# A change to a kernel

A Trainium2 kernel in Tile for eight cores. Each change is traced through the code before it is run; then its result is given, and at the end why.

## The inputs

From the reference program:

~~~python
kernel_name = 'mk_macaron_d2_jaxref_r4_6ea76e'
~~~

The reference program's inputs, by name, type and shape, before any split over the cores:

~~~text
L0_attn_x: bfloat16 [8, 1024, 256]
L0_attn_w_qkv: bfloat16 [256, 768]
L0_attn_w_out: bfloat16 [256, 256]
L0_attn_b_out: bfloat16 [256]
L0_ffn_Wr: bfloat16 [256, 8]
L0_ffn_br: bfloat16 [8]
L0_ffn_W_up: bfloat16 [4, 256, 682]
L0_ffn_b_up: bfloat16 [4, 682]
L0_ffn_W_down: bfloat16 [8, 682, 256]
L0_ffn_b_down: bfloat16 [8, 256]
L1_attn_ln_gamma: bfloat16 [256]
L1_attn_ln_beta: bfloat16 [256]
L1_attn_in_proj_w: bfloat16 [1024, 256]
L1_attn_conv_w: bfloat16 [512, 1, 4]
L1_attn_conv_b: bfloat16 [512]
L1_attn_x_proj_w: bfloat16 [96, 512]
L1_attn_dt_proj_w: bfloat16 [512, 64]
L1_attn_dt_proj_b: bfloat16 [512]
L1_attn_A_log: bfloat16 [512, 16]
L1_attn_D: bfloat16 [512]
L1_attn_out_proj_w: bfloat16 [256, 512]
L1_ffn_W_r: bfloat16 [256, 256]
L1_ffn_W_k: bfloat16 [256, 256]
L1_ffn_W_v: bfloat16 [256, 256]
L1_ffn_mu_r: bfloat16 [256]
L1_ffn_mu_k: bfloat16 [256]
~~~

## The kernel

This version passes the check below. Parts that the changes do not touch are left out, as marked.

~~~python
import concourse.bass as bass
from concourse import mybir
from concourse.masks import make_identity
from concourse.kernels.custom_comms.mesh import tile_mesh_allgather_device, tile_mesh_alltoall_device
F = mybir.dt.float32
B = mybir.dt.bfloat16
ALU = mybir.AluOpType
ACT = mybir.ActivationFunctionType
AX = mybir.AxisListType
GROUPS = [list(range(8))]
NT, D, E, FF = 8, 256, 8, 682
BIG = 3.0e38
LIMIT = 3600.0
FT, BT = 52.0, 24.0
KF = [128, 128, 128, 128, 128, 42]
def input_shard_spec():
    return {"L0_attn_x": (("core_a", "core_b", "hbm"), None, None)}
def run(gen):
    for _ in gen:
        pass
class Stream:
    def __init__(self, gen, total):
        self.gen, self.total, self.t, self.done = gen, total, 0.0, False
    def step(self):
        try:
            self.t += next(self.gen)
        except StopIteration:
            self.done = True
def weave(*streams, until=None):
    while True:
        live = [s for s in streams if not s.done]
        if not live or (until is not None and until.done):
            return
        min(live, key=lambda s: s.t / s.total).step()
class K:
    def __init__(self, tc, ins, outs, pools):
        self.tc, self.nc, self.ins, self.outs = tc, tc.nc, ins, outs
        self.cp, self.wp, self.ps, self.dp = pools
    def const(self, shape, dt, name):
        return self.cp.tile(shape, dt, name=name, tag=name)
    def work(self, shape, dt, tag, bufs=2):
        return self.wp.tile(shape, dt, name=tag, tag=tag, bufs=bufs)
    def pconst(self, shape, dt, name):
        return self.pp.tile(shape, dt, name=name, tag=name, bufs=1)
    def pwork(self, shape, dt, tag, bufs=2):
        return self.pp.tile(shape, dt, name=tag, tag=tag, bufs=bufs)
    def mm(self, shape=(128, 512), dt=F, tag="mm"):
        return self.ps.tile(list(shape), dt, name=tag, tag=tag, bufs=2)
    def ring(self, pool, *tags, bufs=1):
        n = [0]
        def alloc(shape=(128, 512), dt=F):
            n[0] += 1
            t = tags[n[0] % len(tags)]
            return pool.tile(list(shape), dt, name=t, tag=t, bufs=bufs)
        return alloc
# ... lines 56 to 68 left out
        self.ident = c([128, 128], B, "ident")
        make_identity(nc, self.ident[:])
        self.ones = c([128, 128], B, "ones")
# ... lines 72 to 103 left out
    def setup_late(self):
# ... lines 105 to 113 left out
        self.bo = pc([1, 2, D], B, "bo")
        nc.sync.dma_start(self.bo[:], ins["L0_attn_b_out"][:].unsqueeze(0).unsqueeze(0).to_broadcast([1, 2, D]))
        self.wnat = {}
        for nm, key, nb in (("L1_ffn_W_r", "wr", 2), ("L1_ffn_W_k", "wk", 2), ("L1_ffn_W_v", "wv", 2), ("L1_attn_in_proj_w", "win", 8)):
# ... lines 118 to 134 left out
        nc.gpsimd.memset(self.mask[:], BIG)
        nc.gpsimd.affine_select(self.mask[:], self.mask[:], pattern=[[1, 128]], compare_op=ALU.is_ge, fill=0.0, base=0, channel_multiplier=-1)
        self.mask2 = pc([128, 128], F, "cmask2")
        nc.gpsimd.memset(self.mask2[:], BIG)
        nc.gpsimd.affine_select(self.mask2[:], self.mask2[:], pattern=[[-1, 128]], compare_op=ALU.is_ge, fill=-BIG, base=0, channel_multiplier=1)
        self.nsel = pc([128, 4, 16], B, "nsel")
        nc.gpsimd.memset(self.nsel[:], 0.0)
# ... lines 142 to 144 left out
    def make_grid(self):
        nc = self.nc
        self.grid = self.const([128, 6, 15], F, "grid")
        g0 = self.grid[:, 0, :]
        nc.gpsimd.iota(g0, [[1, 15]], base=1, channel_multiplier=0, allow_small_or_imprecise_dtypes=True)
        for r in range(5, -1, -1):
            nc.vector.tensor_scalar(self.grid[:, r, :], g0, 16.0 ** -(r + 1), None, ALU.mult)
    def make_vec(self):
        nc = self.nc
        p = self.mm((128, 128), B)
        nc.tensor.transpose(p[:, 0:24], self.stage[0:24, :], self.ident[0:24, 0:24])
        self.bup = self.const([128, 24], F, "bup")
        nc.vector.tensor_copy(self.bup[:], p[:, 0:24])
    def make_vec_late(self):
        nc = self.nc
        p = self.mm((128, 128), B)
        nc.tensor.transpose(p[:, 0:44], self.stage2[0:44, :], self.ident[0:44, 0:44])
        self.vec = self.const([128, 44], F, "vec")
        nc.vector.tensor_copy(self.vec[:], p[:, 0:44])
    def v(self, nm, i):
        r = self.vrow[nm] + i
        return self.vec[:, r:r + 1]
    def setup_attn(self):
        nc, c = self.nc, self.pconst
        self.wq = c([128, 2, 16, 32], B, "wq")
        self.wk = c([128, 2, 16, 32], B, "wk")
        for w, o, s in ((self.wq, 0, 0.25), (self.wk, 256, 1.0)):
            nc.gpsimd.memset(w[:], 0.0)
            for k in range(2):
                nc.vector.tensor_scalar(w[:, k, :, 0:16], self.wqkv[:, k, o:o + 256].rearrange("p (h i) -> p h i", i=16), s, None, ALU.mult)
        self.V = c([128, NT, 16, 17], B, "V")
        nc.gpsimd.memset(self.V[:, :, :, 16:17], 1.0)
        self.kq = {}
    def tpose(self, dst, srcs, scale=None, eng="v"):
        nc = self.nc
        p = self.mm((128, 512), B)
        off, n = 0, srcs[0].shape[1]
        for s in srcs:
            m = s.shape[0]
            nc.tensor.transpose(p[0:n, off:off + m], s, self.ident[0:m, 0:m])
            off += m
        if scale is None:
            nc.vector.tensor_copy(dst, p[0:n, 0:off])
        else:
            for d_, sc in zip(dst, scale):
                nc.vector.tensor_scalar(d_, p[0:n, 0:off], sc, None, ALU.mult)
    def setup_l1(self):
        nc, c = self.nc, self.const
        om = c([128, 4], F, "om")
        r = self.vrow["L1_ffn_mu_r"]
        nc.vector.tensor_scalar(om[:], self.vec[:, r:r + 4], -1.0, 1.0, ALU.mult, ALU.add)
        self.rk = {}
        for key, o in (("wr", 0), ("wk", 2)):
            cur, prv = c([128, 2, D], B, key + "T"), c([128, 2, D], B, key + "Tp")
            for k in range(2):
                self.tpose((cur[:, k, :], prv[:, k, :]), [self.wnat[key][:, b, 128 * k:128 * k + 128] for b in range(2)],
                           scale=(self.vec[:, r + o + k:r + o + k + 1], om[:, o + k:o + k + 1]))
                yield 1.0
            self.rk[key] = (cur, prv)
        self.wvT = c([128, 2, D], B, "wvT")
        for k in range(2):
            self.tpose((self.wvT[:, k, :],), [self.wnat["wv"][:, b, 128 * k:128 * k + 128] for b in range(2)], scale=(0.25,))
            yield 0.6
        cw = c([128, 4, 4], F, "cw")
        nc.vector.tensor_copy(cw[:], self.convw[:])
        self.WcT = []
        for tap in range(4):
            t = c([128, 2, 512], B, f"WcT{tap}")
            sc = self.pwork([128, 4, D], B, "convs", 1)
            for b in range(4):
                nc.gpsimd.tensor_scalar(sc[:, b, :], self.wnat["win"][:, b, :], cw[:, b, tap:tap + 1], 1.0, ALU.mult, ALU.mult)
            yield 0.5
            for k in range(2):
                self.tpose(t[:, k, :], [sc[:, b, 128 * k:128 * k + 128] for b in range(4)])
                yield 0.6
            self.WcT.append(t)
        self.WzT = c([128, 2, 512], B, "WzT")
        for k in range(2):
            self.tpose(self.WzT[:, k, :], [self.wnat["win"][:, 4 + b, 128 * k:128 * k + 128] for b in range(4)])
            yield 0.6
        self.xpT = c([128, 4, 96], B, "xpT")
        for b in range(4):
            self.tpose(self.xpT[:, b, :], [self.wnat["xp"][:, 128 * b:128 * b + 128]])
            yield 0.6
# ... lines 229 to 236 left out
        nc.scalar.activation(self.A[:], self.alog[:], ACT.Exp)
        nc.vector.tensor_scalar(self.A[:], self.A[:], -1.0, None, ALU.mult)
        self.diagD = []
        for b in range(4):
            t = c([128, 128], B, f"diagD{b}")
            nc.vector.tensor_scalar(t[:], self.ident[:], self.v("L1_attn_D", b), None, ALU.mult)
            self.diagD.append(t)
    def stats(self, x, eps=1e-5):
        nc, n = self.nc, x.shape[1]
        mv = self.work([128, 4, 2], F, "mv", 6)
        sts = []
        for i in range(n):
            st = self.work([128, 6], F, "bnst", 4)
            nc.vector.bn_stats(st[:], x[:, i, :])
            sts.append(st)
        for i in range(n):
            nc.vector.bn_aggr(mv[:, i, :], sts[i][:])
        return mv, self.rsqrt(mv[:, 0:n, 1], eps)
    def rsqrt(self, var, eps):
        nc, n = self.nc, var.shape[1]
        ve = self.work([128, 4], F, "ve", 6)
        nc.gpsimd.tensor_scalar(ve[:, 0:n], var, 1.0, eps, ALU.mult, ALU.add)
        rs = self.work([128, 4], F, "rs", 6)
        nc.gpsimd.tensor_tensor(rs[:, 0:n], ve[:, 0:n], self.mhalf[:, 0:n], ALU.pow)
        return rs
    def normT(self, x, dst, ps, evac="v", lag=1.0):
        nc, n = self.nc, x.shape[1]
        mv, rs = self.stats(x)
        yield lag
        xn = self.work([128, 4, D], B, "xn", 3)
        for i in range(n):
            nc.vector.tensor_scalar(xn[:, i, :], x[:, i, :], mv[:, i, 0:1], rs[:, i:i + 1], ALU.subtract, ALU.mult)
        yield 1.0
        yield from self.tposeN(xn, dst, n, ps, evac)
    def tposeN(self, xn, dst, n, ps, evac="v"):
        nc = self.nc
        per = 2 if n <= 2 else 1
        for q in range(0, 2, per):
            p = ps((128, per, 128 * n), B)
            for k in range(per):
                for i in range(n):
                    nc.tensor.transpose(p[:, k, 128 * i:128 * i + 128], xn[:, i, 128 * (q + k):128 * (q + k) + 128], self.ident[:])
            if evac[q % len(evac)] == "a":
                nc.scalar.activation(dst[:, q:q + per, :], p[:], ACT.Copy)
            else:
                nc.vector.tensor_copy(dst[:, q:q + per, :], p[:])
            yield 1.0
    def scores(self, x, S, t0, xnT, ps, evac="av"):
# ... lines 285 to 290 left out
        lg = self.work([128, n, E], F, "slog")
        nc.vector.tensor_tensor(lg[:], p[:], self.br[:].unsqueeze(1).to_broadcast([128, n, E]), ALU.add)
        yield 1.0
        m = self.work([128, n], F, "smax")
# ... lines 295 to 302 left out
        rc = self.work([128, n], F, "srec")
# ... lines 304 to 306 left out
    def up(self, xnT, c, g, f, mid, ps):
# ... lines 308 to 313 left out
        else:
            t = self.mid5[g] if f == 5 else self.mp.tile([128, 512], B, name=f"mid{g}{f}", tag=f"mid{g}{f}", bufs=1)
# ... lines 316 to 319 left out
    def down_psum(self, t, g, mid, ps):
        nc = self.nc
        c, i = divmod(t, 4)
        p = ps()
        for f in range(6):
            nc.tensor.matmul(p[:], mid[c, g, f][:, 128 * i:128 * i + 128], self.Wd[:, 2 * g:2 * g + 2, f, :], start=(f == 0), stop=(f == 5))
            if f == 2:
                yield 0.8
        self.pd = p
    def Ytile(self):
        return self.pwork([128, E, D], B, "Yexp", self.ybufs)
    def down_store(self, Y, t, g, mid, ps, eng="a"):
        nc = self.nc
        yield from self.down_psum(t, g, mid, ps)
        p = self.pd
        dst = Y[:, 2 * g:2 * g + 2, :].rearrange("p e d -> p (e d)")
        if eng == "a":
            nc.scalar.activation(dst, p[:], ACT.Copy)
        else:
            nc.vector.tensor_copy(dst, p[:])
    def moe_early(self, xnT, mid, Y, ts, pu, pd):
        for g in range(5):
            for f in range(6):
                if g < 4:
                    self.up(xnT, 0, g, f, mid, pu)
                    yield 0.6
                if g > 0 and f % 2 == 1 and f // 2 < len(ts):
                    yield from self.down_store(Y[ts[f // 2]], ts[f // 2], g - 1, mid, pd)
                    yield 0.8
    def moe_up1(self, xnT, mid, pu):
        for g in range(4):
            for f in range(6):
                self.up(xnT, 1, g, f, mid, pu)
                yield 0.6
    def combine(self, t, Y, G, x, xo, ps, gated=False, engs="vvavpvap"):
        nc = self.nc
        if not gated:
            dg = self.work([128, E, 128], B, "dg", 2)
            for e in range(E):
                g = G[:, t, e:e + 1]
                if engs[e] == "p":
                    nc.gpsimd.tensor_scalar(dg[:, e, :], self.ident[:], g, 1.0, ALU.mult, ALU.mult)
                elif engs[e] == "a":
                    nc.scalar.activation(dg[:, e, :], self.ident[:], ACT.Copy, scale=g)
                else:
                    nc.vector.tensor_scalar(dg[:, e, :], self.ident[:], g, None, ALU.mult)
            yield 1.0
        p = ps((128, 256))
        for e in range(E):
            nc.tensor.matmul(p[:], self.ident[:] if gated else dg[:, e, :], Y[:, e, :], start=(e == 0), stop=(e == E - 1))
        yield 1.0
        nc.vector.tensor_tensor(xo, x, p[:], ALU.add)
    def down_gate(self, t, mid, G, x, xo, ps):
        nc = self.nc
        for g in range(4):
            yield from self.down_psum(t, g, mid, ps)
            p = self.pd
            for e in range(2):
                nc.vector.scalar_tensor_tensor(xo, p[:, 256 * e:256 * e + 256], G[:, t, 2 * g + e:2 * g + e + 1],
                                               x if g + e == 0 else xo, ALU.mult, ALU.add)
            yield 0.8
    def down_gated(self, Y, t, mid, G, ps):
        nc = self.nc
        for g in range(4):
            yield from self.down_psum(t, g, mid, ps)
            p = self.pd
            for e in range(2):
                nc.scalar.activation(Y[:, 2 * g + e, :], p[:, 256 * e:256 * e + 256], ACT.Copy, scale=G[:, t, 2 * g + e:2 * g + e + 1])
            yield 0.8
    def route(self, S, ps, out):
        nc, tc = self.nc, self.tc
        mine = self.work([128, E, NT], F, "a2a_in", 2)
        nc.vector.tensor_copy(mine[:], S[:].rearrange("p t e -> p e t"))
        sc = self.work([128, 8, NT], F, "a2a_out", 2)
        tile_mesh_alltoall_device(tc, sc[:], mine[:], replica_groups=GROUPS)
        s = sc[:].rearrange("p r t -> p (r t)")
        lo = self.work([128, 1], F, "lo", 2)
        nc.vector.memset(lo[:], 0.0)
        yield 2.6
        for r in range(6):
            cmp = self.work([128, 15, 64], B, "cmp", 1)
            nc.vector.scalar_tensor_tensor(cmp[:], s.unsqueeze(1).to_broadcast([128, 15, 64]), lo[:, 0:1],
                                           self.grid[:, r, :].unsqueeze(2).to_broadcast([128, 15, 64]), ALU.subtract, ALU.is_ge)
            cnt = self.work([128, 15], B, "cnt", 2)
            with nc.allow_low_precision("counts up to 64 are exact in bf16"):
                nc.vector.tensor_reduce(cnt[:], cmp[:], AX.X, ALU.add)
            yield 2.4
            p = ps((128, 15))
            nc.tensor.matmul(p[:], self.ones[:], cnt[:], start=True, stop=True)
            ge = self.work([128, 15], F, "ge", 2)
            j = self.work([128, 1], F, "jj", 2)
            nc.vector.tensor_scalar(ge[:], p[:], 1023.5, None, ALU.is_ge, ALU.add, accum_out=j[:])
            lo2 = self.work([128, 1], F, "lo", 2)
            nc.vector.scalar_tensor_tensor(lo2[:], j[:], 16.0 ** -(r + 1), lo[:], ALU.mult, ALU.add)
            lo = lo2
            yield 0.9
        thr = self.work([128, 8, 1], F, "thr", 2)
        tile_mesh_allgather_device(tc, thr[:], lo[:], "R p f -> S p R f", replica_groups=GROUPS)
        yield 1.2
        m = self.work([128, NT, E], F, "gmask", 2)
        nc.vector.tensor_tensor(m[:], S[:], thr[:].rearrange("p e o -> p (o e)").unsqueeze(1).to_broadcast([128, NT, E]), ALU.is_ge)
        G = self.work([128, NT, E], F, "G", 2)
        nc.vector.scalar_tensor_tensor(G[:], m[:], 0.5, S[:], ALU.mult, ALU.mult)
        out.append(G)
        yield 0.3
    def qkv(self, x, b, ps):
        nc = self.nc
        xnT = self.pwork([128, 2, 256], B, "xnT", 2)
        yield from self.normT(x, xnT[:], ps, "v")
        sq = []
        for g in range(4):
            p = ps((128, 2, 256))
            for a, w in enumerate((self.wq, self.wk)):
                for k in range(2):
                    nc.tensor.matmul(p[:, a, :], w[:, k, 4 * g:4 * g + 4, :], xnT[:, k, :], start=(k == 0), stop=(k == 1))
            t = self.pconst([128, 2, 256], B, f"kq{g}{b}")
            nc.vector.tensor_copy(t[:], p[:])
            self.kq[g, b] = t
            sq.append(self.pwork([128, 512], B, "qksq", 4))
            nc.gpsimd.tensor_tensor(sq[g][:], t[:].rearrange("p a l -> p (a l)"), t[:].rearrange("p a l -> p (a l)"), ALU.mult)
            yield 0.6
        p = ps((128, 2, 256))
        for i in range(2):
            for k in range(2):
                nc.tensor.matmul(p[:, i, :], xnT[:, k, 128 * i:128 * i + 128], self.wqkv[:, k, 512:768], start=(k == 0), stop=(k == 1))
        nc.vector.tensor_copy(self.V[:, 2 * b:2 * b + 2, :, 0:16], p[:].rearrange("p t (h i) -> p t h i", i=16))
        yield 0.6
        p = ps()
        for g in range(4):
            nc.tensor.matmul(p[0:16, :], self.nsel[:, g, :], sq[g][:], start=(g == 0), stop=(g == 3))
        nc.vector.tensor_reduce(self.norm[:, b, :], p[0:16, :].rearrange("p (a l) -> p a l", a=2), AX.X, ALU.max)
        yield 0.6
    def check_range(self, ps):
        nc = self.nc
        m = self.work([16, 2], F, "nmax", 1)
        nc.vector.tensor_reduce(m[:], self.norm[:].rearrange("p b a -> p a b"), AX.X, ALU.max)
        pr = self.work([16, 1], F, "nprod", 1)
        nc.vector.tensor_tensor(pr[:], m[:, 0:1], m[:, 1:2], ALU.mult)
        ok = self.work([16, 1], B, "nok", 1)
        nc.vector.tensor_scalar(ok[:], pr[:], LIMIT, None, ALU.is_le)
        p = ps((1, 1))
        nc.tensor.matmul(p[:], self.ones[0:16, 0:1], ok[:], start=True, stop=True)
        self.flag = self.work([1, 1], mybir.dt.int32, "nflag", 1)
        nc.vector.tensor_scalar(self.flag[:], p[:], 15.5, None, ALU.is_lt)
    def exact_attention(self, x, b, pss, psm, pst):
        nc = self.nc
        nc.sync.dma_start(x, self.backup[b][:])
        ob = self.ob[b] = self.pwork([128, 2, 16, 16], B, "ob", 2)
        for h in range(16):
            g, j = divmod(h, 4)
            r = slice(32 * j, 32 * j + 32)
            for qi in range(2):
                nk = 2 * b + qi + 1
                n = 128 * nk
                s = pss((128, 1024))
                for kt in range(nk):
                    nc.tensor.matmul(s[:, 128 * kt:128 * kt + 128], self.kq[g, b][r, 0, 128 * qi:128 * qi + 128],
                                     self.kq[g, kt // 2][r, 1, 128 * (kt % 2):128 * (kt % 2) + 128], start=True, stop=True)
                sf = self.pwork([128, 1024], F, "Yexp", self.ybufs)
                if nk > 1:
                    nc.vector.tensor_copy(sf[:, 0:n - 128], s[:, 0:n - 128])
                nc.vector.tensor_tensor(sf[:, n - 128:n], s[:, n - 128:n], self.mask2[:], ALU.min)
                nm = self.work([128, 1], F, "xmax", 2)
                nc.vector.tensor_reduce(nm[:], sf[:, 0:n], AX.X, ALU.max)
                nn = self.work([128, 1], F, "xneg", 2)
                nc.vector.tensor_scalar(nn[:], nm[:], -1.0, None, ALU.mult)
                pr = self.pwork([128, 1024], B, "prob", 4)
                den = self.work([128, 1], F, "xden", 2)
                nc.scalar.activation(pr[:, 0:n], sf[:, 0:n], ACT.Exp, bias=nn[:], accum_out=den[:])
                pt = psm((128, 1024), B)
                for kt in range(nk):
                    nc.tensor.transpose(pt[:, 128 * kt:128 * kt + 128], pr[:, 128 * kt:128 * kt + 128], self.ident[:])
                pT = self.pwork([128, 1024], B, "prob", 4)
                nc.vector.tensor_copy(pT[:, 0:n], pt[:, 0:n])
                o = pst((128, 16))
                for kt in range(nk):
                    nc.tensor.matmul(o[:], pT[:, 128 * kt:128 * kt + 128], self.V[:, kt, h, 0:16], start=(kt == 0), stop=(kt == nk - 1))
                rd = self.work([128, 1], F, "xrec", 2)
                nc.vector.reciprocal(rd[:], den[:])
                nc.vector.tensor_scalar(ob[:, qi, h, :], o[:], rd[:], None, ALU.mult)
    def attention(self, b, pss, pso):
        nc = self.nc
        nk = 2 * b + 2
        units = [(g, kp, hp) for g in range(4) for kp in range(b + 1) for hp in range(2)]
        st, o = {}, {}
        ob = self.ob[b] = self.pwork([128, 2, 16, 16], B, "ob", 2)
        def qk(u):
            g, kp, hp = u
            s = pss((128, 2, 2, 256))
            for kk in range(2):
                q0 = 128 * kk if kp == b else 0
                for jj in range(2):
                    j = 2 * hp + jj
                    nc.tensor.matmul(s[:, jj, kk, q0:256], self.kq[g, kp][32 * j:32 * j + 32, 1, 128 * kk:128 * kk + 128],
                                     self.kq[g, b][32 * j:32 * j + 32, 0, q0:256], start=True, stop=True)
            st[u] = s
        def pv(u):
            g, kp, hp = u
            if kp == 0 and hp == 0:
                if g % 2 == 0:
                    o["t"] = pso((128, 2, 2, 4, 17))
                o[g] = o["t"][:, g % 2]
            pr = st.pop(u)
            for kk in range(2):
                kt = 2 * kp + kk
                for jj in range(2):
                    j = 2 * hp + jj
                    for qi in range(kk if kp == b else 0, 2):
                        nc.tensor.matmul(o[g][:, qi, j, :], pr[:, jj, kk, 128 * qi:128 * qi + 128], self.V[:, kt, 4 * g + j, :],
                                         start=(kt == 0 and j == 0 and qi == 0 and g % 2 == 0), stop=(kt == nk - 1 and j == 3 and qi == 1 and g % 2 == 1))
            if kp == b and hp == 1 and g % 2 == 1:
                rc = self.pwork([128, 2, 2, 4], F, "rcp", 2)
                nc.vector.reciprocal(rc[:], o["t"][:, :, :, :, 16])
                for gg in range(2):
                    h = 4 * (g - 1 + gg)
                    nc.vector.tensor_tensor(ob[:, :, h:h + 4, :], o["t"][:, gg, :, :, 0:16], rc[:, gg].unsqueeze(3).to_broadcast([128, 2, 4, 16]), ALU.mult)
        qk(units[0])
        for n, u in enumerate(units):
            if n + 1 < len(units):
                qk(units[n + 1])
            g, kp, hp = u
            s = st[u]
            pr = self.pwork([128, 2, 2, 256], B, "prob", 4)
            if kp < b:
                nc.scalar.activation(pr[:], s[:], ACT.Exp)
            else:
                for kk in range(2):
                    nc.scalar.activation(pr[:, :, kk, 128 * kk:256], s[:, :, kk, 128 * kk:256], ACT.Exp)
                for kk in range(2):
                    d = pr[:, :, kk, 128 * kk:128 * kk + 128]
                    nc.vector.tensor_tensor(d, d, self.mask[:].unsqueeze(1).to_broadcast([128, 2, 128]), ALU.min)
            st[u] = pr
            if n > 0:
                pv(units[n - 1])
            yield 0.9 if kp < b else 0.75
        pv(units[-1])
    def out_proj(self, x, b, psm):
        nc = self.nc
        obT = self.pwork([128, 2, 256], B, "obT", 2)
        yield from self.tposeN(self.ob[b][:].rearrange("p t h i -> p t (h i)"), obT[:], 2, psm, "v")
        p = psm((128, 2, 256))
        nc.tensor.matmul(p[:], self.ones[0:1, :], self.bo[:], start=True, stop=False)
        for i in range(2):
            for k in range(2):
                nc.tensor.matmul(p[:, i, :], obT[:, k, 128 * i:128 * i + 128], self.wo[:, k, :], start=False, stop=(i == 1 and k == 1))
        yield 1.0
        nc.vector.tensor_tensor(x, x, p[:], ALU.add)
        yield 1.0
    def rwkv(self, x, out, c, xT, ps, lag=1.0):
        nc = self.nc
        o, L = 256 * c, 256
        yield from self.normT(x, xT[:, :, 1 + o:1 + o + L], ps, "a", lag=lag)
        (kc, kp), (rc, rp) = self.rk["wk"], self.rk["wr"]
        p = ps((128, 2, 256))
        for b in range(2):
            for k in range(2):
                nc.tensor.matmul(p[:, b, :], kc[:, k, 128 * b:128 * b + 128], xT[:, k, 1 + o:1 + o + L], start=(k == 0), stop=False)
                nc.tensor.matmul(p[:, b, :], kp[:, k, 128 * b:128 * b + 128], xT[:, k, o:o + L], start=False, stop=(k == 1))
        yield 1.2
        rl = self.pwork([128, 2, 256], B, "krelu", 1)
# ... lines 580 to 583 left out
        for i in range(2):
            q = o + 128 * i
            for k in range(2):
                nc.tensor.matmul(p[:, i, :], xT[:, k, 1 + q:1 + q + 128], rc[:, k, :], start=(k == 0), stop=False)
                nc.tensor.matmul(p[:, i, :], xT[:, k, q:q + 128], rp[:, k, :], start=False, stop=(k == 1))
        yield 1.5
        th = self.pwork([128, 2, 256], B, "rth", 1)
# ... lines 591 to 596 left out
        m = self.pwork([128, 2, 256], F, "rm", 1)
        nc.vector.scalar_tensor_tensor(m[:], th[:], 1.0, p[:], ALU.add, ALU.mult)
        nc.gpsimd.tensor_tensor(out, x, m[:], ALU.add)
        yield 2.0
    def prep(self, x, c, hT, ps, s, lag=1.5, pool=False):
# ... lines 602 to 610 left out
        nc.gpsimd.tensor_tensor(rr, rs[:, 0:2], rs2[:, 0:2], ALU.mult)
        nc.gpsimd.tensor_scalar(c1, rs[:, 0:2], 1.0, 1.0, ALU.mult, ALU.add)
        nc.gpsimd.tensor_tensor(c0, mv[:, 0:2, 0], rs[:, 0:2], ALU.mult)
        nc.gpsimd.tensor_scalar(c0, c0, -1.0, 0.0, ALU.mult, ALU.add)
        yield 2.0 * lag - 1.0
        hn = self.work([128, 4, D], B, "xn", 3)
# ... lines 617 to 619 left out
        for i in range(2):
            nc.gpsimd.tensor_scalar(x[:, i, :], x[:, i, :], c1[:, i:i + 1], c0[:, i:i + 1], ALU.mult, ALU.add)
        p = ps((128, 2, 256), B)
        for k in range(2):
            for i in range(2):
                nc.tensor.transpose(p[:, k, 128 * i:128 * i + 128], hn[:, i, 128 * k:128 * k + 128], self.ident[:])
        yield 1.0
        for k in range(2):
# ... lines 628 to 667 left out
        cd = self.dp.tile([16, 256], B, name="cdram", tag="cdram", bufs=2)
# ... lines 669 to 698 left out
    def scan_state(self, s):
        nc = self.nc
        L = 256
# ... lines 702 to 704 left out
        def diag(q):
            t = self.pwork([128, 2, 128, 4], B, "dB", 3)
            for i in range(2):
                nc.vector.tensor_tensor(t[:, i], self.identr[:], s["bt"][:, i, 4 * q:4 * q + 4].unsqueeze(1).to_broadcast([128, 128, 4]), ALU.mult)
            dBs[q] = t
        def drive(n, q):
            p = self.pq.tile([128, 2, 256], F, name="pb", tag="pb", bufs=3)
            for bb in range(2):
                b = 2 * q + bb
                for i in range(2):
                    nc.tensor.matmul(p[:, bb, 128 * i:128 * i + 128], s["uT"][:, i, 128 * b:128 * b + 128], dBs[n // 4][:, i, :, n % 4], start=True, stop=True)
                pbs[n, b] = p[:, bb, :]
        def decay(k):
            n, b = steps[k]
            a = self.pwork([128, 256], F, "dA", 10)
            nc.scalar.activation(a[:], s["delta"][:, b, :], ACT.Exp, scale=self.A[:, b, n:n + 1])
            dAs[n, b] = a
        def accum(n):
            if n == 0:
                s["y"] = [self.pq.tile([128, 2, 256], F, name=f"y{q}", tag=f"y{q}", bufs=1) for q in range(2)]
                for b in range(4):
                    nc.tensor.matmul(s["y"][b // 2][:, b % 2, :], self.diagD[b][:], s["uc"][:, b, :], start=(b % 2 == 0), stop=False)
            for q in range(2):
                nc.tensor.matmul(s["y"][q][:].rearrange("p a l -> p (a l)"), self.ident[:], hs[n][:, 2 * q:2 * q + 2, :].rearrange("p a l -> p (a l)"), start=False, stop=(n == 15))
        def close(n, keep):
            if keep:
                nc.gpsimd.tensor_copy(s["last"][:, n, :], hs[n][:, :, L - 1])
            nc.gpsimd.tensor_tensor(hs[n][:], hs[n][:], s["crep"][n // 4][:, n % 4, :].unsqueeze(1).to_broadcast([128, 4, L]), ALU.mult)
        def step(k, prev):
            n, b = steps[k]
            if b == 0:
                hs[n] = self.pwork([128, 4, 256], B, "h", 4)
            nc.vector.tensor_tensor_scan(hs[n][:, b, :], dAs[n, b][:], pbs[n, b], 0.0 if prev is None else prev[:, n, b:b + 1], ALU.mult, ALU.add)
        return dict(diag=diag, drive=drive, decay=decay, accum=accum, close=close, step=step)
    def scan(self, ss, c):
        AHEAD = 8
# ... lines 741 to 749 left out
        for k in range(64):
# ... lines 751 to 760 left out
            if b % 2 == 0:
                if b == 2 and n > 1:
                    e["accum"](n - 2)
                if n < 15:
                    e["drive"](n + 1, b // 2)
                elif more:
                    nx["drive"](0, b // 2)
            e["step"](k, prev)
            if b == 0 and n > 0:
                e["close"](n - 1, more)
            if c and k == 1:
                ss[c - 1]["em"]["close"](15, True)
            if c and k == 4:
                ss[c - 1]["em"]["accum"](14)
                ss[c - 1]["em"]["accum"](15)
            if c and k == 7:
                self.gate(ss[c - 1])
            yield 0.75
        if not more:
            e["close"](15, False)
            e["accum"](14)
            e["accum"](15)
    def gate(self, s):
        nc = self.nc
        s["y3"] = self.pwork([128, 4, 256], B, "z", 1)
        for q in range(2):
            nc.vector.tensor_tensor(s["y3"][:, 2 * q:2 * q + 2, :], s["sz"][:, 2 * q:2 * q + 2, :], s["y"][q][:], ALU.mult)
    def finish(self, s, x, ps):
        nc = self.nc
        p = ps((128, 2, 256))
        for i in range(2):
            for b in range(4):
                nc.tensor.matmul(p[:, i, :], s["y3"][:, b, 128 * i:128 * i + 128], self.woT[:, b, :], start=(b == 0), stop=(b == 3))
        yield 1.0
        nc.vector.tensor_tensor(x, x, p[:], ALU.add)
        yield 1.0
    def send(self, fin, t0, nt):
        nc = self.nc
        ev = self.pwork([128, 8, 2 * D], B, "every", 1)
        tile_mesh_allgather_device(self.tc, ev[:], fin[:].rearrange("p t d -> p (t d)"), "R p f -> S p R f", replica_groups=GROUPS)
        yield 1.0
        for i in range(nt):
            o = 128 * (t0 + i)
            nc.sync.dma_start(self.outs[0][:, o:o + 128, :].rearrange("r p d -> p r d"), ev[:, :, D * i:D * i + D])
ORDERED = {mybir.EngineType.Activation, mybir.EngineType.PE, mybir.EngineType.DVE, mybir.EngineType.Pool}
def kernel(tc, ins, outs):
    nc = tc.nc
    with tc.sbuf_pool(name="const", bufs=1) as cp, tc.sbuf_pool(name="work", bufs=2) as wp, \
            tc.psum_pool(name="ps", bufs=2) as ps, tc.tile_pool(name="dram", bufs=2, space=bass.MemoryType.DRAM) as dp, \
# ... lines 810 to 812 left out
        X = [cp.tile([128, 2, D], F, name=f"X{t}", tag=f"X{t}")[:] for t in range(4)]
        with tc.sbuf_pool(name="ph1", bufs=1) as k.pp, tc.psum_pool(name="psA", bufs=2) as pacc:
            accs = k.ring(pacc, "acc0", "acc1")
            acc, oacc, tl = accs, k.ring(pacc, "acc0"), k.ring(pacc, "acc1")
            psu = tc.psum_pool(name="psU", bufs=1, reuse_waits="tile")
            uring = k.ring(psu.__enter__(), "u0", "u1", "u2", "u3")
            k.ybufs = 2
            k.setup()
            S = k.work([128, NT, E], F, "S", 2)
            xm = [k.work([128, 2, 512], B, "xm", 2)[:] for c in range(2)]
            weave(Stream(k.scores(k.xin[0][:], S, 0, xm[0], k.mm), 1), Stream(k.scores(k.xin[1][:], S, 4, xm[1], acc), 1))
            k.make_grid()
            k.make_vec()
            mid, G = {}, []
            Y = {t: k.Ytile() for t in range(2)}
            k.setup_late()
            route = Stream(k.route(S, k.mm, G), 1)
            route.step()
            k.setup_attn()
            k.mid1 = {(g, f): k.pconst([128, 512], B, f"mid1{g}{f}") for g in range(4) for f in range(6)}
            for g in range(4):
                nc.gpsimd.memset(k.mid1[g, 5][:], 0.0)
                nc.gpsimd.memset(k.mid1[g, 5][32:64, :], 1.0)
            def bulk():
                yield from k.moe_early(xm[0], mid, Y, range(2), uring, acc)
                yield from k.moe_up1(xm[1], mid, uring)
            bulk = Stream(bulk(), 1)
            weave(route, bulk, until=route)
            G = G[0]
            def xi(t):
                return k.xin[t // 4][:, t % 4, :]
            def xo(t):
                return X[t // 2][:, t % 2, :]
            S2 = k.work([128, NT, E], F, "S", 2)
            xm2 = []
            k.ob = {}
            k.norm = k.const([16, 4, 2], F, "qknorm")
            k.backup = {}
            def tail(b, ps, evac="v", first=True):
                if first:
                    k.backup[b] = dp.tile([128, 2, D], F, name=f"backup{b}", tag=f"backup{b}", bufs=1)
                    nc.sync.dma_start(k.backup[b][:], X[b])
                yield from k.out_proj(X[b], b, ps)
                if b % 2 == 0 and first:
                    xm2.append(k.work([128, 2, 512], B, "xm", 2)[:])
                yield from k.scores(X[b], S2, 2 * b, xm2[b // 2][:, :, 256 * (b % 2):256 * (b % 2) + 256], ps, evac)
            def gates(ts):
                for t in ts:
                    yield from k.down_gate(t, mid, G, xi(t), xo(t), k.mm)
            def start():
                for t in range(2):
                    yield from k.combine(t, Y[t], G, xi(t), xo(t), acc, engs="vvvpvvvp")
                yield from k.qkv(X[0], 0, acc)
            bulk.t, bulk.total = 0.0, 14.0
            weave(bulk, Stream(start(), 12.0))
            psu.__exit__(None, None, None)
            pss = tc.psum_pool(name="psS", bufs=2, reuse_waits="tile")
            pq = pss.__enter__()
            s2 = k.ring(pq, "s2", bufs=2)
            def ahead(b):
                if b < 3:
                    yield from gates((2 * b + 2, 2 * b + 3))
                    yield from k.qkv(X[b + 1], b + 1, k.mm)
                else:
                    k.make_vec_late()
                    yield from k.setup_l1()
            for b in range(4):
                side = [Stream(ahead(b), 19.0 if b < 3 else 20.0)]
                if b > 0:
                    side.append(Stream(tail(b - 1, tl), 9.0))
                weave(Stream(k.attention(b, s2, oacc), 6.0 + 7.2 * b), *side)
            k.check_range(k.mm)
            run(tail(3, tl, "a"))
            with tc.If(nc.values_load(k.flag[:], min_val=0, max_val=1) != 0):
                for b in range(4):
                    k.exact_attention(X[b], b, s2, k.mm, oacc)
                    run(tail(b, tl, first=False))
            pss.__exit__(None, None, None)
        with tc.sbuf_pool(name="ph2", bufs=1) as k.pp, tc.psum_pool(name="psB", bufs=1, reuse_waits="tile") as k.pq:
            m2, yr, pbr = k.ring(k.pq, "m2"), k.ring(k.pq, "y0", "y1"), k.ring(k.pq, "pb", bufs=3)
            mid, G = {}, []
            k.mid1, k.ybufs = None, 4
            Y = {t: k.Ytile() for t in range(2)}
            route = Stream(k.route(S2, yr, G), 1)
            early = Stream(k.moe_early(xm2[0], mid, Y, range(2), k.mm, pbr), 1)
            route.step()
            xT1 = k.pconst([128, 2, 1 + 1024], B, "xT1")
            hT = k.pconst([128, 2, 3 + 1024], B, "hT")
            nc.gpsimd.memset(xT1[:, :, 0:1], 0.0)
            nc.gpsimd.memset(hT[:, :, 0:3], 0.0)
            weave(route, early)
            G = G[0]
            chunks = [dict() for _ in range(4)]
            def front(c, ps, engs):
                for t in (2 * c, 2 * c + 1):
                    yield from k.combine(t, Y[t], G, xo(t), xo(t), ps, gated=t > 1, engs=engs)
                yield from k.rwkv(X[c], X[c], c, xT1, ps, lag=1.5 if c == 0 else 3.5)
                yield from k.prep(X[c], c, hT, ps, chunks[c], lag=1.5 if c == 0 else 3.0, pool=c > 0)
            def back(c):
                if c < 3:
                    yield 5.0
                fin = k.pwork([128, 2, D], B, "fin", 1)
                pr = m2
                yield from k.finish(chunks[c], X[c], pr)
                yield from k.rwkv(X[c], fin[:], c, xT1, pr, lag=3.5 if c < 3 else 1.5)
                yield from k.send(fin, 2 * c, 2)
            def downs(ts, ps):
                for t in ts:
                    Y[t] = k.Ytile()
                    yield from k.down_gated(Y[t], t, mid, G, ps)
            def rest():
                yield from downs((2, 3), yr)
                yield from k.moe_up1(xm2[1], mid, k.mm)
            weave(Stream(front(0, pbr, "vvpavvpa"), 39.3), Stream(rest(), 27.0))
            k.identr = k.pconst([128, 128, 4], B, "identr")
            nc.gpsimd.tensor_copy(k.identr[:], k.ident[:].unsqueeze(2).to_broadcast([128, 128, 4]))
            chunks[0]["em"] = k.scan_state(chunks[0])
            for c in range(4):
                main = Stream(k.scan(chunks, c), 64 * 0.75)
                side = []
                if c < 3:
                    side.append(Stream(front(c + 1, k.mm, "vpavpvap"), FT))
                def other(c=c):
                    if c > 0:
                        yield from back(c - 1)
                    if c < 2:
                        yield from downs((2 * c + 4, 2 * c + 5), m2)
                side.append(Stream(other(), (14.0, 35.0, 26.0, 26.0)[c]))
                weave(main, *side)
            k.gate(chunks[3])
            run(back(3))
~~~

## The check

Each version is built for the chip and then run in the instruction-level simulator with its race detector on. The run must end, and the outputs must be finite and agree with the reference within bounds. A version can fail by a data race, a semaphore race, a deadlock, NaN or inf, wrong values, a read of memory that it has not written, or a refusal by the build. The simulator fills memory that was never written with NaN and refuses most reads of bytes that still belong to an earlier tile. Tile gives a tile its slot at its first write; tiles of one tag take their slots in the order in which the code first writes them, while other ready work may be reordered; a deadlock over slots is found when the kernel is built.

## Change 1, to the kernel above

~~~diff
--- before.py
+++ after.py
@@ -172,7 +172,8 @@
             nc.gpsimd.memset(w[:], 0.0)
             for k in range(2):
                 nc.vector.tensor_scalar(w[:, k, :, 0:16], self.wqkv[:, k, o:o + 256].rearrange("p (h i) -> p h i", i=16), s, None, ALU.mult)
-        self.V = c([128, NT, 16, 17], B, "V")
+        self.V = c([128, NT, 16, 32], B, "V")
+        nc.gpsimd.memset(self.V[:, :, :, 16:32], 0.0)
         nc.gpsimd.memset(self.V[:, :, :, 16:17], 1.0)
         self.kq = {}
     def tpose(self, dst, srcs, scale=None, eng="v"):
@@ -210,7 +211,7 @@
         self.WcT = []
         for tap in range(4):
             t = c([128, 2, 512], B, f"WcT{tap}")
-            sc = self.pwork([128, 4, D], B, "convs", 1)
+            sc = self.pwork([128, 4, D], B, "Yexp", self.ybufs)
             for b in range(4):
                 nc.gpsimd.tensor_scalar(sc[:, b, :], self.wnat["win"][:, b, :], cw[:, b, tap:tap + 1], 1.0, ALU.mult, ALU.mult)
             yield 0.5
@@ -400,19 +401,19 @@
             cmp = self.work([128, 15, 64], B, "cmp", 1)
             nc.vector.scalar_tensor_tensor(cmp[:], s.unsqueeze(1).to_broadcast([128, 15, 64]), lo[:, 0:1],
                                            self.grid[:, r, :].unsqueeze(2).to_broadcast([128, 15, 64]), ALU.subtract, ALU.is_ge)
-            cnt = self.work([128, 15], B, "cnt", 2)
-            with nc.allow_low_precision("counts up to 64 are exact in bf16"):
-                nc.vector.tensor_reduce(cnt[:], cmp[:], AX.X, ALU.add)
-            yield 2.4
-            p = ps((128, 15))
-            nc.tensor.matmul(p[:], self.ones[:], cnt[:], start=True, stop=True)
+            yield 1.4
+            p = ps((128, 15, 8))
+            for q in range(8):
+                nc.tensor.matmul(p[:], self.ones[:], cmp[:, :, 8 * q:8 * q + 8], start=(q == 0), stop=(q == 7))
+            cnt = self.work([128, 15], F, "cnt", 2)
+            nc.vector.tensor_reduce(cnt[:], p[:], AX.X, ALU.add)
             ge = self.work([128, 15], F, "ge", 2)
             j = self.work([128, 1], F, "jj", 2)
-            nc.vector.tensor_scalar(ge[:], p[:], 1023.5, None, ALU.is_ge, ALU.add, accum_out=j[:])
+            nc.vector.tensor_scalar(ge[:], cnt[:], 1023.5, None, ALU.is_ge, ALU.add, accum_out=j[:])
             lo2 = self.work([128, 1], F, "lo", 2)
             nc.vector.scalar_tensor_tensor(lo2[:], j[:], 16.0 ** -(r + 1), lo[:], ALU.mult, ALU.add)
             lo = lo2
-            yield 0.9
+            yield 1.2
         thr = self.work([128, 8, 1], F, "thr", 2)
         tile_mesh_allgather_device(tc, thr[:], lo[:], "R p f -> S p R f", replica_groups=GROUPS)
         yield 1.2
@@ -435,7 +436,7 @@
             t = self.pconst([128, 2, 256], B, f"kq{g}{b}")
             nc.vector.tensor_copy(t[:], p[:])
             self.kq[g, b] = t
-            sq.append(self.pwork([128, 512], B, "qksq", 4))
+            sq.append(self.pwork([128, 512], B, "qksq", 2))
             nc.gpsimd.tensor_tensor(sq[g][:], t[:].rearrange("p a l -> p (a l)"), t[:].rearrange("p a l -> p (a l)"), ALU.mult)
             yield 0.6
         p = ps((128, 2, 256))
@@ -497,14 +498,13 @@
                 rd = self.work([128, 1], F, "xrec", 2)
                 nc.vector.reciprocal(rd[:], den[:])
                 nc.vector.tensor_scalar(ob[:, qi, h, :], o[:], rd[:], None, ALU.mult)
-    def attention(self, b, pss, pso):
-        nc = self.nc
-        nk = 2 * b + 2
-        units = [(g, kp, hp) for g in range(4) for kp in range(b + 1) for hp in range(2)]
+    def attention(self, b, pss, pso, psm):
+        nc = self.nc
+        pairs = [(g, kp) for g in range(4) for kp in range(b + 1)]
         st, o = {}, {}
         ob = self.ob[b] = self.pwork([128, 2, 16, 16], B, "ob", 2)
-        def qk(u):
-            g, kp, hp = u
+        def qk(u, hp):
+            g, kp = u
             s = pss((128, 2, 2, 256))
             for kk in range(2):
                 q0 = 128 * kk if kp == b else 0
@@ -512,35 +512,11 @@
                     j = 2 * hp + jj
                     nc.tensor.matmul(s[:, jj, kk, q0:256], self.kq[g, kp][32 * j:32 * j + 32, 1, 128 * kk:128 * kk + 128],
                                      self.kq[g, b][32 * j:32 * j + 32, 0, q0:256], start=True, stop=True)
-            st[u] = s
-        def pv(u):
-            g, kp, hp = u
-            if kp == 0 and hp == 0:
-                if g % 2 == 0:
-                    o["t"] = pso((128, 2, 2, 4, 17))
-                o[g] = o["t"][:, g % 2]
-            pr = st.pop(u)
-            for kk in range(2):
-                kt = 2 * kp + kk
-                for jj in range(2):
-                    j = 2 * hp + jj
-                    for qi in range(kk if kp == b else 0, 2):
-                        nc.tensor.matmul(o[g][:, qi, j, :], pr[:, jj, kk, 128 * qi:128 * qi + 128], self.V[:, kt, 4 * g + j, :],
-                                         start=(kt == 0 and j == 0 and qi == 0 and g % 2 == 0), stop=(kt == nk - 1 and j == 3 and qi == 1 and g % 2 == 1))
-            if kp == b and hp == 1 and g % 2 == 1:
-                rc = self.pwork([128, 2, 2, 4], F, "rcp", 2)
-                nc.vector.reciprocal(rc[:], o["t"][:, :, :, :, 16])
-                for gg in range(2):
-                    h = 4 * (g - 1 + gg)
-                    nc.vector.tensor_tensor(ob[:, :, h:h + 4, :], o["t"][:, gg, :, :, 0:16], rc[:, gg].unsqueeze(3).to_broadcast([128, 2, 4, 16]), ALU.mult)
-        qk(units[0])
-        for n, u in enumerate(units):
-            if n + 1 < len(units):
-                qk(units[n + 1])
-            g, kp, hp = u
-            s = st[u]
+            st[u, hp] = s
+        def expo(u, hp):
+            s = st[u, hp]
             pr = self.pwork([128, 2, 2, 256], B, "prob", 4)
-            if kp < b:
+            if u[1] < b:
                 nc.scalar.activation(pr[:], s[:], ACT.Exp)
             else:
                 for kk in range(2):
@@ -548,11 +524,51 @@
                 for kk in range(2):
                     d = pr[:, :, kk, 128 * kk:128 * kk + 128]
                     nc.vector.tensor_tensor(d, d, self.mask[:].unsqueeze(1).to_broadcast([128, 2, 128]), ALU.min)
-            st[u] = pr
+            st[u, hp] = pr
+        def pv(u):
+            g, kp = u
+            if kp == 0:
+                o[g] = pso((128, 256))
+            for kk in range(2):
+                q0 = 128 * kk if kp == b else 0
+                for j in range(4):
+                    nc.tensor.matmul(o[g][32 * j:32 * j + 32, q0:256], self.V[:, 2 * kp + kk, 4 * g + j, :], st[u, j // 2][:, j % 2, kk, q0:256],
+                                     start=(kp == 0 and kk == 0), stop=(kp == b and kk == 1))
+            if kp == b:
+                of = self.pwork([128, 256], B, "oT", 1)
+                nc.vector.tensor_copy(of[:], o[g][:])
+                o[g] = of
+        def norm(g):
+            p = psm((128, 2, 128), B)
+            for qi in range(2):
+                nc.tensor.transpose(p[:, qi, :], o[g][:, 128 * qi:128 * qi + 128], self.ident[:])
+            t = p[:].rearrange("p t (j i) -> p t j i", j=4)
+            rc = self.pwork([128, 2, 4], F, "rcp", 2)
+            nc.vector.reciprocal(rc[:], t[:, :, :, 16])
+            nc.vector.tensor_tensor(ob[:, :, 4 * g:4 * g + 4, :], t[:, :, :, 0:16], rc[:].unsqueeze(3).to_broadcast([128, 2, 4, 16]), ALU.mult)
+        qk(pairs[0], 0)
+        qk(pairs[0], 1)
+        late = None
+        for n, u in enumerate(pairs):
+            w = 0.9 if u[1] < b else 0.75
+            expo(u, 0)
+            if n + 1 < len(pairs):
+                qk(pairs[n + 1], 0)
+            yield w
+            expo(u, 1)
+            if n + 1 < len(pairs):
+                qk(pairs[n + 1], 1)
             if n > 0:
-                pv(units[n - 1])
-            yield 0.9 if kp < b else 0.75
-        pv(units[-1])
+                pv(pairs[n - 1])
+                if late is not None:
+                    norm(late)
+                late = pairs[n - 1][0] if pairs[n - 1][1] == b else None
+            yield w
+        pv(pairs[-1])
+        if late is not None:
+            norm(late)
+        yield 0.5
+        norm(3)
     def out_proj(self, x, b, psm):
         nc = self.nc
         obT = self.pwork([128, 2, 256], B, "obT", 2)
@@ -835,9 +851,13 @@
                 nc.gpsimd.memset(k.mid1[g, 5][32:64, :], 1.0)
             def bulk():
                 yield from k.moe_early(xm[0], mid, Y, range(2), uring, acc)
+                k.early_done = True
                 yield from k.moe_up1(xm[1], mid, uring)
             bulk = Stream(bulk(), 1)
+            k.early_done = False
             weave(route, bulk, until=route)
+            while not k.early_done:
+                bulk.step()
             G = G[0]
             def xi(t):
                 return k.xin[t // 4][:, t % 4, :]
@@ -880,10 +900,11 @@
                 side = [Stream(ahead(b), 19.0 if b < 3 else 20.0)]
                 if b > 0:
                     side.append(Stream(tail(b - 1, tl), 9.0))
-                weave(Stream(k.attention(b, s2, oacc), 6.0 + 7.2 * b), *side)
+                weave(Stream(k.attention(b, s2, oacc, k.mm if b == 3 else tl), 6.0 + 7.2 * b), *side)
             k.check_range(k.mm)
+            unsafe = nc.values_load(k.flag[:], min_val=0, max_val=1)
             run(tail(3, tl, "a"))
-            with tc.If(nc.values_load(k.flag[:], min_val=0, max_val=1) != 0):
+            with tc.If(unsafe != 0):
                 for b in range(4):
                     k.exact_attention(X[b], b, s2, k.mm, oacc)
                     run(tail(b, tl, first=False))
~~~

### Trace

1. The hunks, in order.
 - `V` becomes [128, 8, 16, 32] bf16, with a second Pool memset.
 - `convs` (1 slot) becomes tag `Yexp`, `ybufs` slots.
 - `route` matmuls `cmp` in eight slices into a (128,15,8) PSUM tile; `cnt` becomes fp32.
 - `qksq` drops from 4 slots to 2.
 - `attention` is rewritten: pairs, transposed output in one `acc0` tile per g, new tag `oT` (1 slot), new function `norm` using `psm` (`tl`, or `k.mm` at b = 3).
 - `early_done` forces `moe_early` to be fully emitted.
 - `values_load` moves before `tail(3)`.

2. V. Columns 16:32 are zeroed, then 16:17 set to 1.0, both on Pool with a dependency that Tile tracks. Columns 0:16 of tiles 2b, 2b+1 are written by `qkv(b)`. `pv` reads `self.V[:, 2 * kp + kk, 4 * g + j, :]` with kp ≤ b, so all 32 columns exist before the read. `exact_attention` still slices 0:16.

3. `Yexp` for `sc`. The tile is 2 KiB; the tag's slot is 4 KiB, with ybufs = 2 in phase 1. Y[0] and Y[1] are last read by `combine` in `start()`, long before `setup_l1` at b = 3. Each `sc` is written by Pool and read by transposes in the next steps. Four taps rotate over two slots, and `exact_attention` comes later. No slot is held by a later reader.

4. Route. `ones` is [128,128]; each rhs slice is [128,15,8], 120 columns, 480 bytes of one bank. q = 0 starts the group and q = 7 ends it over the same region. Summing 8 columns gives the count of 64×128 entries, at most 8192, exact in fp32. `cnt` is fp32, so no low-precision guard is needed. VectorE reads one PSUM operand. `cmp` has one slot: round r+1 writes after round r's matmuls, which depend on nothing later. In phase 2 `ps` is `yr`, whose banks hold 480 bytes easily, and its tile is consumed in the step that allocates it.

5. `qksq` with 2 slots. `sq[2]`'s Pool multiply needs the slot of `sq[0]`, whose reader is the later matmul `self.nsel[:, g, :], sq[g][:]` with g = 0. Is this a cycle? Suppose every engine keeps written order (`ORDERED` suggests it; its use is left out). PE reaches nsel g=0 after the g=2, g=3 and V matmuls, which need `wq`, `xnT` and PSUM slots freed by VectorE copies of `t`. None needs Pool's `sq[2]`. nsel g=0 needs only `sq[0]`, and it frees the slot; Pool then writes `sq[2]`, nsel g=1 frees the slot for `sq[3]`, and nsel g=2, 3 follow. Within `qkv` there is no cycle.

6. Woven neighbours could close one: a Pool result needed by PE or VectorE and emitted between `sq[2]` and nsel. In `ahead(b)`, gates cost 2×4×1.6 = 12.8 and normT 3.0; `sq[2]` is emitted at 17.0/19 = 0.89, nsel at 18.8/19 = 0.99. Attention issues nothing on Pool. `tail` issues `rsqrt` on Pool when its time is 3.0/9 = 0.33, before the window. Its end, near 0.89, is softmax work into S2, partly left out; no later PE work in that window appears to need it. In `start()`, `combine`'s Pool work precedes `qkv`, and the other stream is `moe_up1`; the body of `up` is partly left out, though Pool cannot evacuate its PSUM. The printed lines show no cycle.

7. Scores and probabilities. `s2` has two slots of 4 KiB (two banks each). qk(0,0) and qk(0,1) fill both; `qk(next,0)` follows `expo(u,0)`, which frees its slot. `prob` has 4 slots: at trip n, pair n-1 holds two and pair n takes the two of n-2, whose `pv` was emitted at n-1. The last trip emits no qk. On the diagonal, kk = 1 writes only columns 128:256, and `pv` reads from q0 = 128.

8. `pv` accumulation. Outputs `o[g][32 * j:32 * j + 32, q0:256]` are four quadrants of one bank. The Trainium skill's PSUM page says a first matmul clears bits for the whole bank in only the quadrants it writes, so each j's start leaves the others intact. kp = 0, kk = 0 has q0 = 0 always, so the start covers all 256 columns; diagonal kk = 1 adds to 128:256. The stop covers half the columns, and last_mm has no hardware effect. All four use K = 128, so they are column tiles, not row tiles, and may share the bank.

9. `oT` has one slot. For b = 0: n = 1 writes of0; n = 2 runs pv(g=1), whose copy into of1 waits for of0, read by `norm(0)` emitted just after. The transposes on PE need of0 and an `acc1` slot freed by earlier VectorE reads, not of1's copy. They run, of0 is released, the copy proceeds, then the reciprocal. The end runs pv(3), norm(2), norm(3). For b = 1, norm(0) is at n = 3, before of1 at n = 4; after the last trip `late` is None and norm(3) runs. Each g is normalised once.

10. `tl` is now shared by `norm` and `tail` with one slot. `out_proj` keeps its p across `yield 1.0`, from tail fraction 1/9 to 2/9. If `norm` fell inside, its reciprocal would precede the add on VectorE and could deadlock. For b = 1, norm(0) begins at (1.8+1.5+1.8+0.75)/13.2 = 0.44; for b = 2 at (5.1+1.8+0.9)/20.4 = 0.38. `weave` steps the least fraction, so the add is already emitted. At b = 3 `k.mm` is used, and the printed `tpose` uses end inside a step. In `scores`, the lines around p are left out; the visible `lg` consumes p before its next yield. This closes on the visible numbers.

11. `norm` layout. The transpose turns partitions 32j+i into columns; `t[:, :, :, 16]` is the denominator, 0:16 the numerator. VectorE has one PSUM input and an SBUF `rc`. Rounding both to bf16 adds roughly 2^-9 relative, comparable with bf16 `ob`.

12. Loop and flag. `early_done` is set False before the weave and True once `moe_early` ends, so the while loop ends; Y is wholly emitted before `combine`. `unsafe` is read after the flag's write, and `tail(3)` leaves the flag alone.

13. Space in phase 1: V +3840, oT +512, convs −2048, qksq −2048, small tags under 100: about +0.25 KiB. The total cannot be formed.

14. Weighing: the riskiest accesses are the two tags with late readers, `qksq` and `oT`, closed by PE's independence from the waiting write, and `tl`, closed by fractions 0.38 and 0.44 against 0.22. No fault follows from the printed lines; a pass is expected, with deadlock as the remaining risk.

Verdict before the run: it passes the check (chance of passing: 77 in 100).

### Result

The version passed the check.

## Why change 1 passed

A near version read memory that it had not written, or went out of bounds:

~~~text
concourse.bass_interp.WorkerFailure: Worker process crashed during simulation: 1 (exit code 1), 2 (exit code 1), 3 (exit code 1), 4 (exit code 1), 5 (exit code 1), 7 (exit code 1), 8 (exit code 1)
Worker 1 raised RuntimeError: Attempt to read data for sbuf tensor Yexp_309 (id: 61) accessed memory that's uninitialized
(The other workers' errors are in this exception's `raised`, and on stderr.)
~~~

From that version to this one:

~~~diff
--- before.py
+++ after.py
@@ -852,7 +852,11 @@
             def bulk():
                 yield from k.moe_early(xm[0], mid, Y, range(2), uring, acc)
+                k.early_done = True
                 yield from k.moe_up1(xm[1], mid, uring)
             bulk = Stream(bulk(), 1)
+            k.early_done = False
             weave(route, bulk, until=route)
+            while not k.early_done:
+                bulk.step()
             G = G[0]
             def xi(t):
~~~

The fragile place is the emission order of `moe_early` against `combine` in phase 1. `weave(route, bulk, until=route)` stops emitting `bulk` once `route` ends, so the `yield` costs decide how much of Y has been written in code order.

`moe_early` costs 24×0.6 + 8×1.6 = 27.2. With the old yields, `route` costs 2.6 + 6×3.3 + 1.5 = 23.9. `bulk` then stops at 24.0, with only the two group-3 stores left. `weave(bulk, Stream(start(), 12.0))` emits each of those before the `combine` that reads it: a narrow margin that protected the kernel before the change.

The new yields, 1.4 + 1.2 a round, cut `route` to 19.7, so `bulk` stops at 20.0. Group 3 of Y[0] and groups 2 and 3 of Y[1] are then unwritten. `combine(0)` is soon emitted and reads `Y[:, e, :]` up to expert 7. The near version stopped there: "sbuf tensor Yexp_309 ... uninitialized", likely Y[0], since the message does not say which tile.

`while not k.early_done: bulk.step()` runs `moe_early` to its end, whatever the weights, before `start()` is woven. The rule comes from the code and the message: a read emitted before its write gets no dependency on that write.

On a chip. No chip run of this version is shown, and a pass in the simulator leaves that open.

The trace in hindsight. The forecast was right. Step 12 decided it: "Y is wholly emitted before `combine`". The trace did not see why the loop is needed: step 4 passes over the shorter yields, and step 14 names `qksq`, `oT` and `tl` as riskiest instead of Y. The pass settles for the simulator the doubts on slots, accumulation and bf16 normalisation. Steps 5, 6 and 10 leaned on left-out lines of `scores`, `up` and the use of `ORDERED`; step 13 could not form the space total.

To carry over. When a change alters `yield` costs in streams woven by weight, recount how far each stream has been emitted when an `until` stream ends, and check that every tile read afterwards has its writes emitted before that read.
